# A change to a kernel

A Trainium2 kernel in raw Bass. Each change is traced through the code before it is run; then its result is given, and at the end why.

## The inputs

The reference program's inputs, by name, type and shape:

~~~text
x: float32 [8, 256, 256]
ctx_1024: float32 [8, 120, 256]
L0_attn_Wq: float32 [256, 1024]
L0_attn_Wk: float32 [256, 1024]
L0_attn_Wv: float32 [256, 1024]
L0_attn_Wo: float32 [1024, 256]
L0_attn_bo: float32 [256]
L0_xattn_Wq: float32 [256, 256]
L0_xattn_Wk: float32 [256, 256]
L0_xattn_Wv: float32 [256, 256]
L0_xattn_gru_wih: float32 [768, 256]
L0_xattn_gru_whh: float32 [768, 256]
L0_xattn_gru_bih: float32 [768]
L0_xattn_gru_bhh: float32 [768]
L0_xattn_slot_norm_w: float32 [256]
L0_xattn_input_norm_w: float32 [256]
L0_ffn_gate_w: float32 [256, 8]
L0_ffn_gate_b: float32 [8]
L0_ffn_sh_w1: float32 [256, 1024]
L0_ffn_sh_b1: float32 [1024]
L0_ffn_sh_w2: float32 [1024, 256]
L0_ffn_sh_b2: float32 [256]
L0_ffn_ew1: float32 [8, 256, 1024]
L0_ffn_eb1: float32 [8, 1024]
L0_ffn_ew2: float32 [8, 1024, 256]
L0_ffn_eb2: float32 [8, 256]
~~~

## The kernel

This version passes the check below. Parts that the changes do not touch are left out, as marked.

~~~python
from contextlib import ExitStack
import concourse.bass as bass
from concourse import mybir
F32 = mybir.dt.float32
F16 = mybir.dt.float16
BF16 = mybir.dt.bfloat16
U32 = mybir.dt.uint32
ALU = mybir.AluOpType
ACT = mybir.ActivationFunctionType
AX = mybir.AxisListType.X
ds = bass.ds
P = 128
WS = 64.0
LN_EPS = 1e-5
RMS_EPS = 1e-6
SUM_EPS = 1e-6
TOP_EPS = 1e-9
class Stage:
    def __init__(self, nc, ctx, name, steps=("done",), unit=1, ahead=1):
        self.sem = ctx.enter_context(nc.semaphore(name))
        self.steps, self.unit, self.ahead = list(steps), unit, ahead
        if ahead:
            nc.gpsimd.sem_inc(self.sem, unit * len(self.steps) * ahead)
    def did(self, step, instruction):
        assert step in self.steps
        instruction.then_inc(self.sem, self.unit)
    def at(self, item, step=None):
        i = len(self.steps) - 1 if step is None else self.steps.index(step)
        return item * (self.unit * len(self.steps)) + self.unit * (len(self.steps) * self.ahead + i + 1)
def need(engine, stage, item, step=None):
    value = stage.at(item, step)
    if isinstance(value, int) and value <= 0:
        return
    engine.wait_ge(stage.sem, value)
def settle(engine, spare):
    engine.sem_inc(spare, 1)
def three_passes(pe, out, pairs, **kw):
    products = [(w[i], a[j]) for w, a in pairs for i, j in ((0, 0), (0, 1), (1, 0))]
    for n, (w, a) in enumerate(products):
        last = pe.matmul(out, w, a, start=n == 0, stop=n == len(products) - 1, **kw)
    return last
def decoder_layer(nc, a, out):
    PE, SC, VE, PO, SY = nc.tensor, nc.scalar, nc.vector, nc.gpsimd, nc.sync
    NB, S, D = a["x"].shape
    M = a["ctx_1024"].shape[1]
    INNER = a["L0_attn_Wq"].shape[1]
    HD = 64
    E, _, I = a["L0_ffn_ew1"].shape
    T = NB * S
    NT, DC, IC = T // P, D // P, I // P
    PAIRS = INNER // P
    G3 = 3 * D
    GT = 512
    NG = T // GT
    BG = GT // S
    ITERS = 3
    TG = GT // P
    NTILE = 2 * T // P + E - 1
    SCALE = float(HD) ** -0.5
    XSCALE = float(D) ** -0.5
    top = ExitStack()
    with top:
        def sb(ctx, name, shape, dt=F32):
            return ctx.enter_context(nc.sbuf_tensor(name, shape, dt))
        ps = top.enter_context(nc.psum_tensor("ps", [P, 8, 512], F32))
        def stage(ctx, name, *steps, unit=1, ahead=1):
            return Stage(nc, ctx, name, steps or ("done",), unit, ahead)
        spare = {e: top.enter_context(nc.semaphore(f"spare_{k}")) for e, k in ((SC, "sc"), (VE, "ve"))}
# ... lines 69 to 71 left out
        mask = sb(top, "mask", [P, P], BF16)
        identb = sb(top, "identb", [P, P], BF16)
# ... lines 74 to 77 left out
        xT = [sb(top, f"xT{i}", [P, DC, T], F16) for i in range(2)]
        idx0 = sb(top, "idx0", [P, 2, NT], mybir.dt.int32)
        top_w = sb(top, "top_w", [P, 2, NT])
        tile_e = sb(top, "tile_e", [P, NTILE], mybir.dt.int32)
        mid = top.enter_context(ExitStack())
        rows_x = nc.dram_tensor("rows_x", [NTILE * P, D], F32, kind="Internal").ap()
        rows_y = nc.dram_tensor("rows_y", [NTILE * P, D], F32, kind="Internal").ap()
# ... lines 85 to 105 left out
        constv.did("mask", VE.tensor_copy(mask[:, :], maskf[:, :]))
        constv.did("identb", VE.tensor_copy(identb[:, :], ident[:, :]))
        constv.did("iota", VE.tensor_copy(iota[:, :], iotai[:, :]))
        def cut(v, hi, lo, src, chain, names, scale=WS):
            chain.did(names[0], v.tensor_scalar(hi, src, scale, None, ALU.mult))
            return chain, names[1], (lambda: v.scalar_tensor_tensor(lo, src, scale, hi, ALU.mult, ALU.subtract))
        with ExitStack() as c:
# ... lines 113 to 120 left out
            prob = sb(c, "prob", [P, 2, 384])
            pT = sb(c, "pT", [P, 2, 384])
            oT = [sb(c, f"oT{i}", [P, PAIRS, S], F16) for i in range(2)]
            mx = sb(c, "mx", [P, 2, 2])
            nmx = sb(c, "nmx", [P, 2, 2])
# ... lines 126 to 134 left out
            ld_bo = stage(c, "ld_bo", unit=16)
            w_cut = stage(c, "w_cut", "hi", "lo")
            x_tr = stage(c, "x_tr", ahead=2)
            x_hi = stage(c, "x_hi", ahead=2)
            x_lo = stage(c, "x_lo", ahead=2)
            bo_add = stage(c, "bo_add")
            zero = stage(c, "zero", "qpad", "oT_hi", "oT_lo")
# ... lines 142 to 145 left out
            zero.did("qpad", VE.memset(qpad[:, :, :], 0.0))
            srcs = [a[f"L0_attn_W{k}"].rearrange("(c p) n -> p c n", p=P) for k in "qkv"]
            srcs.append(a["L0_attn_Wo"].rearrange("(s p) n -> p s n", p=P))
            for n, src in enumerate(srcs):
                need(SC, w_cut, n - 2)
                st = wst[n % 2]
                dst = st[:, :, :] if n < 3 else st[:, :, :].rearrange("p c n -> p (c n)").rearrange(
                    "p (s n) -> p s n", s=PAIRS)
                SC.dma_start(dst, src).then_inc(ld_w[n % 2].sem, 16)
            for n in range(4):
                need(VE, ld_w[n % 2], n // 2)
                st = wst[n % 2]
                if n < 3:
                    hi, lo, src = wqkv[0][:, :, n, :], wqkv[1][:, :, n, :], st[:, :, :]
                else:
                    src = st[:, :, :].rearrange("p c n -> p (c n)")
                    hi, lo = (w[:, :, :].rearrange("p s n -> p (s n)") for w in wo)
                w_cut.did("hi", VE.tensor_scalar(hi, src, WS, None, ALU.mult))
                need(VE, w_cut, n, "hi")
                w_cut.did("lo", VE.scalar_tensor_tensor(lo, src, WS, hi, ALU.mult, ALU.subtract))
            need(PO, ld_xs, 0)
            need(PO, ld_bo, 0)
            bo_add.did("done", PO.tensor_tensor(
                xs[:, :, :], xs[:, :, :], bo[:, :].unsqueeze(1).broadcast_to((P, NT, D)), ALU.add))
            need(PE, const, 0, "ident")
            xv = a["x"].rearrange("b (t p) d -> b p t d", p=P)
            with nc.Fori(0, NB // 2) as i:
                for u in range(2):
                    b = i * 2 + u
# ... lines 175 to 179 left out
                    for ch in range(DC):
                        for t in range(S // P):
                            tr = PE.transpose(ps[:, u, ch * S + t * P:ch * S + t * P + P],
                                              xin[u][:, t, ch * P:ch * P + P], ident[:, :])
                    x_tr.did("done", tr)
                    pv = ps[:, u, :].rearrange("p (c t) -> p c t", c=DC)
                    need(SC, x_tr, b)
                    x_hi.did("done", SC.copy(xT[0][:, :, ds(b * S, S)], pv))
                    need(VE, x_hi, b)
                    x_lo.did("done", VE.tensor_tensor(xT[1][:, :, ds(b * S, S)], pv,
                                                      xT[0][:, :, ds(b * S, S)], ALU.subtract))
            qk_mm = stage(c, "qk_mm")
            v_mm = stage(c, "v_mm")
            s_mm = stage(c, "s_mm")
            pt_mm = stage(c, "pt_mm")
            o_mm = stage(c, "o_mm")
            y_mm = stage(c, "y_mm")
            qkv_ev = stage(c, "qkv_ev", "k", "q0", "q1")
            v_ev = stage(c, "v_ev")
            smax = stage(c, "smax", "q0", "q1", "neg")
            expo = stage(c, "expo", "h0q0", "h0q1", "h1q0", "h1q1")
            norm = stage(c, "norm", "recip", "h0q0", "h0q1", "h1q0", "h1q1")
            pt_ev = stage(c, "pt_ev")
            o_ev = stage(c, "o_ev", "hi", "lo")
            ln = stage(c, "ln", "add", "st0", "st1", "ag0", "ag1", "eps", "out0", "out1")
            ln_pow = stage(c, "ln_pow")
            nc.all_engine_barrier()
            def project(n, b, p):
                need(PE, qkv_ev, n - 1)
                need(PE, v_ev, n - 1)
                cols = ds(p * P, P)
                for k in range(2):
                    w = [[wqkv[h][:, ch, k, cols] for h in range(2)] for ch in range(DC)]
                    x = [[xT[h][:, ch, ds(b * S, S)] for h in range(2)] for ch in range(DC)]
                    mm = three_passes(PE, ps[:, 0, k * S:(k + 1) * S], list(zip(w, x)))
                qk_mm.did("done", mm)
                for t in range(S // P):
                    x = [[xT[h][:, ch, ds(b * S + t * P, P)] for h in range(2)] for ch in range(DC)]
                    w = [[wqkv[h][:, ch, 2, cols] for h in range(2)] for ch in range(DC)]
                    mm = three_passes(PE, ps[:, 1, t * P:(t + 1) * P], list(zip(x, w)))
                v_mm.did("done", mm)
            def project_out(n):
                need(SC, qk_mm, n)
                need(SC, s_mm, n - 1)
                qkv_ev.did("k", SC.mul(kT[:, :], ps[:, 0, S:2 * S], 1 / WS))
                for h in range(2):
                    r = slice(HD * h, HD * h + HD)
                    qkv_ev.did(f"q{h}", SC.mul(qpad[r, h, :], ps[r, 0, 0:S], 1 / WS))
            def values_out(n, u):
                need(SC, v_mm, n)
                need(SC, o_mm, n - 2)
                v_ev.did("done", SC.mul(v_sb[u][:, :, :], ps[:, 1, 0:S].rearrange("p (t n) -> p t n", n=P), 1 / WS))
            def scores(m):
                need(PE, qkv_ev, m)
                need(PE, expo, m - 1)
                for h in range(2):
                    for t in range(2):
                        o = ps[:, 2 + h, 0:P] if t == 0 else ps[:, 2 + h, P:3 * P]
                        PE.matmul(o, qpad[:, h, t * P:t * P + P], kT[:, 0:(t + 1) * P], start=True, stop=False)
                        mm = PE.matmul(ps[:, 2 + h, 2 * P * t:2 * P * t + P], identb[:, :], mask[:, :],
                                       start=False, stop=True)
                s_mm.did("done", mm)
            sv = ps[:, 2:4, :]
            def softmax(m):
                need(VE, s_mm, m)
                need(VE, expo, m - 1)
                smax.did("q0", VE.tensor_reduce(mx[:, :, 0:1], sv[:, :, 0:P], AX, ALU.max))
                smax.did("q1", VE.tensor_reduce(mx[:, :, 1:2], sv[:, :, P:3 * P], AX, ALU.max))
                need(VE, smax, m, "q1")
                smax.did("neg", VE.tensor_scalar(nmx[:, :, :], mx[:, :, :], -SCALE, None, ALU.mult))
                need(SC, smax, m)
                need(SC, pt_mm, m - 1)
                need(SC, norm, m - 1)
                for h in range(2):
                    for t in range(2):
                        r = slice(0, P) if t == 0 else slice(P, 3 * P)
                        expo.did(f"h{h}q{t}", SC.activation(prob[:, h, r], sv[:, h, r], ACT.Exp,
                                                            bias=nmx[:, h, t:t + 1], scale=SCALE,
                                                            accum_out=den[:, h, t:t + 1]))
            def normalise(m):
                need(VE, expo, m)
                norm.did("recip", VE.reciprocal(rden[:, :, :], den[:, :, :]))
                need(VE, norm, m, "recip")
                for h in range(2):
                    for t in range(2):
                        r = slice(0, P) if t == 0 else slice(P, 3 * P)
                        norm.did(f"h{h}q{t}", VE.tensor_scalar(prob[:, h, r], prob[:, h, r], rden[:, h, t:t + 1],
                                                               None, ALU.mult))
            def transpose_prob(m):
                need(PE, norm, m)
                need(PE, pt_ev, m - 1)
                for h in range(2):
                    for blk in range(3):
                        mm = PE.transpose(ps[:, 4 + h, blk * P:blk * P + P], prob[:, h, blk * P:blk * P + P],
                                          ident[:, :])
                pt_mm.did("done", mm)
                need(VE, pt_mm, m)
                need(VE, o_mm, m - 1)
                pt_ev.did("done", VE.tensor_copy(pT[:, :, :], ps[:, 4:6, 0:384]))
            def weigh_values(m, u, slot, batch):
                need(PE, pt_ev, m)
                need(PE, v_ev, m)
                need(PE, o_ev, m - 1)
                for t in range(2):
                    for h in range(2):
                        r = slice(HD * h, HD * h + HD)
                        mm = PE.matmul(ps[r, 7, t * P:S], v_sb[u][:, t, r],
                                       pT[:, h, 256 * t:256 + P * t], start=t == 0, stop=t == 1,
                                       skip_group_check=True)
                o_mm.did("done", mm)
                need(VE, o_mm, m)
                need(VE, y_mm, batch - 1)
                hi, lo = (o[:, ds(slot, 1), :].squeeze(1) if not isinstance(slot, int) else o[:, slot, :] for o in oT)
                o_ev.did("hi", VE.tensor_copy(hi, ps[:, 7, 0:S]))
                need(VE, o_ev, m, "hi")
                o_ev.did("lo", VE.tensor_tensor(lo, ps[:, 7, 0:S], hi, ALU.subtract))
            def output_projection(b, last_item):
                need(PE, o_ev, last_item)
                need(PE, ln, b - 1, "add")
                for t in range(2):
                    o = [[oT[h][:, s, t * P:t * P + P] for h in range(2)] for s in range(PAIRS)]
                    w = [[wo[h][:, s, :] for h in range(2)] for s in range(PAIRS)]
                    mm = three_passes(PE, ps[:, 6, t * D:t * D + D], list(zip(o, w)))
                y_mm.did("done", mm)
                need(VE, y_mm, b)
                y = xs[:, ds(b * 2, 2), :] if not isinstance(b, int) else xs[:, 2 * b:2 * b + 2, :]
                tile = [xs[:, b * 2 + t, :] for t in range(2)]
                need(VE, ln, b - 1)
                need(VE, ln_pow, b - 1)
                ln.did("add", VE.scalar_tensor_tensor(y, ps[:, 6, :].rearrange("p (t n) -> p t n", n=D), 1 / WS, y,
                                                      ALU.mult, ALU.add))
                need(VE, ln, b, "add")
                settle(VE, spare[VE])
                for t in range(2):
                    ln.did(f"st{t}", VE.bn_stats(bst[:, t, :], tile[t]))
                need(VE, ln, b, "st1")
                settle(VE, spare[VE])
                for t in range(2):
                    ln.did(f"ag{t}", VE.bn_aggr(mv[:, t, :], bst[:, t, :]))
                need(VE, ln, b, "ag1")
                ln.did("eps", VE.tensor_scalar(ve[:, :].unsqueeze(2), mv[:, :, 1:2], LN_EPS, None, ALU.add))
                need(PO, ln, b, "eps")
                ln_pow.did("done", PO.tensor_tensor(rstd[:, :], ve[:, :], powh[:, 0:2], ALU.pow))
                need(VE, ln_pow, b)
                for t in range(2):
                    ln.did(f"out{t}", VE.tensor_scalar(tile[t], tile[t], mv[:, t, 0:1], rstd[:, t:t + 1],
                                                       ALU.subtract, ALU.mult))
            def step(n, u, b, p, qkv=True, mid=True, pv=True, pv_slot=None, pv_batch=None):
                if mid:
                    scores(n - 1)
                if pv:
                    transpose_prob(n - 2)
                if mid:
                    softmax(n - 1)
                if qkv:
                    project(n, b, p)
                    project_out(n)
                if pv:
                    weigh_values(n - 2, u, pv_slot, pv_batch)
                if qkv:
                    values_out(n, u)
                if mid:
                    normalise(n - 1)
            need(PE, w_cut, 3)
            need(PE, constv, 0)
            need(PE, zero, 0, "qpad")
            need(VE, bo_add, 0)
            need(PE, x_lo, NB - 1)
            def inner(b):
                with nc.Fori(1, PAIRS // 2) as k:
                    for u in range(2):
                        step(b * PAIRS + k * 2 + u, u, b, k * 2 + u, pv_slot=k * 2 + (u - 2), pv_batch=b)
            step(0, 0, 0, 0, mid=False, pv=False)
            step(1, 1, 0, 1, pv=False)
            inner(0)
            with nc.Fori(1, NB) as b:
                for u in range(2):
                    step(b * PAIRS + u, u, b, u, pv_slot=PAIRS - 2 + u, pv_batch=b - 1)
                output_projection(b - 1, b * PAIRS - 1)
                inner(b)
            N = NB * PAIRS
            step(N, 0, None, None, qkv=False, pv_slot=PAIRS - 2, pv_batch=NB - 1)
            step(N + 1, 1, None, None, qkv=False, mid=False, pv_slot=PAIRS - 1, pv_batch=NB - 1)
            output_projection(NB - 1, N - 1)
            nc.all_engine_barrier()
        slots = sb(mid, "slots", [P, DC, T])
        with ExitStack() as c:
            whh = [sb(c, f"whh{i}", [P, DC, G3], F16) for i in range(2)]
            vw = [sb(c, f"vw{i}", [P, NB, G3], F16) for i in range(2)]
            kq = [sb(c, f"kq{i}", [P, DC, NB * M], F16) for i in range(2)]
            b_tz = sb(c, "b_tz", [P, 6])
            bih = sb(c, "bih", [P, 6])
            bhh = sb(c, "bhh", [P, 6])
            with ExitStack() as q:
# ... lines 374 to 378 left out
                wb = sb(q, "wb", [P, DC, G3])
                ctxt = sb(q, "ctxt", [P, NB, D])
                pnT = sb(q, "pnT", [P, DC, NB * M])
                kqf = sb(q, "kqf", [P, NB * M])
                vwf = sb(q, "vwf", [P, G3])
                sqc = sb(q, "sqc", [P, D])
                ssc = sb(q, "ssc", [P, NB])
                rc = sb(q, "rc", [P, NB])
                nw = sb(q, "nw", [P, 2, DC])
                snw = sb(q, "snw", [P, DC])
# ... lines 389 to 408 left out
                def after(engine):
                    need(engine, line, count[0] - 1)
                def made(ins):
                    line.did("done", ins)
                    count[0] += 1
                def run(engine, make):
                    after(engine)
                    made(make())
                run(VE, lambda: VE.tensor_tensor(b_tz[:, :], bih[:, :], bhh[:, :], ALU.add))
                run(VE, lambda: VE.tensor_scalar(b_tz[:, :], b_tz[:, :], 0.5, None, ALU.mult))
                run(VE, lambda: VE.tensor_scalar(bhh[:, :], bhh[:, :], 0.5, None, ALU.mult))
                run(VE, lambda: VE.tensor_scalar(snw[:, :], nw[:, 1, :], XSCALE * WS, None, ALU.mult))
                for b in range(NB):
                    run(SC, lambda: SC.activation(sqc[0:M, :], ctxt[0:M, b, :], ACT.Square,
                                                  accum_out=ssc[0:M, b:b + 1]))
                run(VE, lambda: VE.tensor_scalar(ssc[0:M, :], ssc[0:M, :], 1.0 / D, RMS_EPS, ALU.mult, ALU.add))
                run(PO, lambda: PO.tensor_tensor(rc[0:M, :], ssc[0:M, :], powh[0:M, 0:NB], ALU.pow))
                run(VE, lambda: VE.tensor_tensor(ctxt[0:M, :, :], ctxt[0:M, :, :],
                                                 rc[0:M, :].unsqueeze(2).broadcast_to((M, NB, D)), ALU.mult))
                for ch in range(DC):
                    after(PE)
                    for b in range(NB):
                        tr = PE.transpose(ps[:, b // 4, (b % 4) * M:(b % 4) * M + M],
                                          ctxt[0:M, b, ch * P:ch * P + P], ident[0:M, 0:M])
# ... lines 433 to 436 left out
                    for w, wt in ((wn[0], wihT), (wn[1], whhT)):
# ... lines 438 to 442 left out
                        run(VE, lambda: VE.tensor_copy(wt[:, ch, :].rearrange("p (k m) -> p k m", k=2),
                                                       ps[:, 0:2, 0:3 * P]))
                run(VE, lambda: VE.tensor_scalar(whh[0][:, :, :], whhT[:, :, :], WS, None, ALU.mult))
                run(VE, lambda: VE.scalar_tensor_tensor(whh[1][:, :, :], whhT[:, :, :], WS, whh[0][:, :, :],
                                                        ALU.mult, ALU.subtract))
# ... lines 448 to 518 left out
            nc.all_engine_barrier()
            def cols(g):
                return ds(g * GT, GT)
            def attend(n, u, g, written):
# ... lines 523 to 531 left out
                A_ve.did("lo", VE.tensor_tensor(lo[:, :, :], src, hi[:, :, :], ALU.subtract))
# ... lines 533 to 623 left out
                yield
            def gate(n, u, g, bank, chunk, hidden, update):
                jobs = []
                if hidden:
# ... lines 628 to 684 left out
            NSTEP = ITERS * NG
            def pair(n, g0, nxt, last=False):
                gru(n, 0, g0, attend(n + 1, 1, g0 + 1, 2 * (n + 1 - NG) + 1))
                gru(n + 1, 1, g0 + 1, iter(()) if last else attend(n + 2, 0, nxt, 2 * (n + 2 - NG) + 1))
# ... lines 689 to 695 left out
        with ExitStack() as c:
# ... lines 697 to 707 left out
            both, before, cnt = (sb(c, k, [P, NT, E]) for k in ("both", "before", "cnt"))
# ... lines 709 to 711 left out
            slot = sb(c, "slot", [P, 2, NT])
# ... lines 713 to 733 left out
            gcut.did("hi", VE.tensor_scalar(gwh[0][:, :, :], gw[:, :, :], WS, None, ALU.mult))
            need(VE, gcut, 0, "hi")
            gcut.did("lo", VE.scalar_tensor_tensor(gwh[1][:, :, :], gw[:, :, :], WS, gwh[0][:, :, :], ALU.mult,
                                                   ALU.subtract))
# ... lines 738 to 740 left out
            def bc(t, n=E):
                return t.unsqueeze(2).broadcast_to((P, t.shape[1], n))
            class Line:
                def __init__(self, start):
                    self.start, self.k = start, 0
                def run(self, engine, make, alone=False):
                    engine.wait_ge(line.sem, self.start + self.k + 1)
                    if alone:
                        settle(engine, spare[engine])
                    self.k += 1
                    line.did("done", make())
            def last_of(f, n):
                for t in range(n):
                    ins = f(t)
                return ins
            def second_norm(g):
# ... lines 757 to 759 left out
                run(SC, lambda: SC.copy(stg[:, :, :], slots[:, :, cols(g)]))
                def back():
                    for t in range(TG):
                        for ch in range(DC):
                            tr = PE.transpose(ps[:, t // 2, (t % 2) * D + ch * P:(t % 2) * D + ch * P + P],
                                              stg[:, ch, t * P:t * P + P], ident[:, :])
                    return tr
# ... lines 767 to 775 left out
                def forth():
                    for ch in range(DC):
                        for t in range(TG):
                            tr = PE.transpose(ps[:, 2 + ch, t * P:t * P + P], y[:, t, ch * P:ch * P + P], ident[:, :])
                    return tr
# ... lines 781 to 784 left out
                def gates():
                    for t in range(TG):
                        x = [[xT[h][:, ch, ds(g * GT + t * P, P)] for h in range(2)] for ch in range(DC)]
                        w = [[gwh[h][:, ch, :] for h in range(2)] for ch in range(DC)]
                        mm = three_passes(PE, ps[:, 4, t * E:t * E + E], list(zip(x, w)))
                    return mm
# ... lines 791 to 813 left out
            def counts():
                rhs = both[:, :, :].rearrange("p t e -> p (t e)")
                PE.matmul(ps[:, 0, 0:P], tri[:, :], rhs, start=True, stop=True)
                return PE.matmul(ps[:, 1, 0:P], ones[:, :], rhs, start=True, stop=True)
# ... lines 818 to 854 left out
        with ExitStack() as c:
# ... lines 856 to 863 left out
            def half(t, k, n, dt=F16):
                v = t[:, :] if t.dtype == dt else t[:, :].bitcast(dt)
                return v[:, k * n:(k + 1) * n]
# ... lines 867 to 893 left out
            SY.dma_start(b1s[:, :], a["L0_ffn_sh_b1"].rearrange("(c p) -> p c", p=P),
                         allow_slow_non_contiguous=True).then_inc(ld_b.sem, 16)
            SY.dma_start(b2s[:, :], a["L0_ffn_sh_b2"].rearrange("(o d) -> o d", o=1).broadcast_to((P, D))).then_inc(
                ld_b.sem, 16)
            SY.dma_start(b1e[:, :, :].rearrange("p e c -> p (e c)"),
                         a["L0_ffn_eb1"].rearrange("e (c p) -> p (e c)", p=P),
                         allow_slow_non_contiguous=True).then_inc(ld_b.sem, 16)
            def piece_of(w1, w2, j):
                if j < DC:
                    return w1.rearrange("(c p) n -> p c n", p=P)[:, j, :]
                j -= DC
                return w2.rearrange("(c p) n -> p c n", p=P)[:, j * IC // 2:(j + 1) * IC // 2, :]
            def fetch(q, j, w1, w2):
                if not isinstance(q, int):
                    need(SY, cut_p, (q - 2) * 4 + j)
                dst = piece[j][:, :] if j < DC else piece[j][:, :].rearrange("p (c n) -> p c n", n=D)
                SY.dma_start(dst, piece_of(w1, w2, j)).then_inc(ld_p[j].sem, 16)
            def cut_piece(q, j, st, item, hi, lo):
                need(VE, ld_p[j], q)
                src = piece[j][:, :]
                st.did("hi", VE.tensor_scalar(hi, src, WS, None, ALU.mult))
                need(VE, st, item, "hi")
                st.did("lo", VE.scalar_tensor_tensor(lo, src, WS, hi, ALU.mult, ALU.subtract))
            def fetch_expert(e):
                for j in range(4):
                    fetch(e + 1, j, a["L0_ffn_ew1"][e], a["L0_ffn_ew2"][e])
            def cut_expert(e, j):
                flat = [[w[i][:, e, :, :].rearrange("p c n -> p (c n)") for i in range(2)] for w in (e1, e2)]
                hi, lo = (v[:, (j % 2) * I:(j % 2 + 1) * I] for v in flat[j // 2])
                cut_piece(e + 1, j, cut_p, e * 4 + j, hi, lo)
            for j in range(4):
                fetch(0, j, a["L0_ffn_sh_w1"], a["L0_ffn_sh_w2"])
            for j in range(4):
                k = j // 2 * 2
                hi, lo = (half(sw, 2 * (k + i) + j % 2, I) for i in range(2))
                cut_piece(0, j, cut_s, j, hi, lo)
            need(PE, cut_s, 3)
            need(SY, cut_s, 3)
            need(SC, ld_b, 2)
            need(VE, ld_b, 2)
            def shared(g):
                def up(k):
                    m = g * IC + k
                    need(PE, H_g, m - 2, "gelu")
                    w = [[s1c[h][:, ch, k * P:k * P + P] for h in range(2)] for ch in range(DC)]
                    x = [[xT[h][:, ch, cols(g)] for h in range(2)] for ch in range(DC)]
                    H_pe.did("done", three_passes(PE, ps[:, k % 2, :], list(zip(w, x))))
                    need(SC, H_pe, m)
                    need(SC, H_lo, m - 2)
                    H_g.did("gelu", SC.activation(hf[k % 2], ps[:, k % 2, :], ACT.Gelu_apprx_tanh,
                                                  bias=b1s[:, k:k + 1], scale=1 / WS))
                    need(SC, H_g, m, "gelu")
                    need(SC, O_pe, g if k >= 2 else g - 1, f"{(k - 2) % IC}")
                    H_g.did("hi", SC.copy(hh[k % 2][0], hf[k % 2]))
                    need(VE, H_g, m, "hi")
                    H_lo.did("done", VE.tensor_tensor(hh[k % 2][1], hf[k % 2], hh[k % 2][0], ALU.subtract))
                    cut_expert(g * 2 + k // 4, k % 4)
                def down(k):
                    m = g * IC + k
                    need(PE, H_lo, m)
                    if k == 0:
                        need(PE, O_ev, g - 1)
                    for t in range(TG):
                        o = ps[:, 4 + t, 0:D]
                        for n_, (i, j) in enumerate(((0, 0), (0, 1), (1, 0))):
                            mm = PE.matmul(o, hh[k % 2][i][:, t * P:t * P + P], s2c[j][:, k, :],
                                           start=k == 0 and n_ == 0, stop=k == IC - 1 and n_ == 2)
                    O_pe.did(f"{k}", mm)
# ... lines 962 to 967 left out
                down(IC - 1)
                x = xs[:, ds(g * TG, TG), :]
                O_ev.did("base", VE.scalar_tensor_tensor(x, x, 2.0, b2s[:, :].unsqueeze(1).broadcast_to((P, TG, D)),
                                                         ALU.mult, ALU.add))
                need(VE, O_pe, g)
                need(VE, O_ev, g, "base")
                O_ev.did("acc", VE.scalar_tensor_tensor(x, ps[:, 4:8, 0:D], 1 / WS, x, ALU.mult, ALU.add))
            need(VE, scat, 2 * NT - 1)
            with nc.Fori(0, NG) as g:
# ... lines 977 to 979 left out
            ld_b2 = stage(c, "ld_b2", unit=16)
            T_pe = stage(c, "T_pe", ahead=3)
            T_hi = stage(c, "T_hi", ahead=2)
            T_lo = stage(c, "T_lo", ahead=2)
            U_pe = stage(c, "U_pe", "0", "1", ahead=3)
            U_z = stage(c, "U_z", "0", "1", ahead=3)
            U_g = stage(c, "U_g", "g0", "g1", "hi", ahead=3)
            U_lo = stage(c, "U_lo", ahead=2)
            D_pe = stage(c, "D_pe", ahead=3)
            D_ev = stage(c, "D_ev", ahead=3)
            nc.all_engine_barrier()
            SY.dma_start(b2e, a["L0_ffn_eb2"].rearrange("(o e) d -> o e d", o=1).broadcast_to((P, E, D))).then_inc(
# ... lines 992 to 995 left out
            def load_rows(i, u):
                need(SY, T_pe, i - 2)
                SY.dma_start(xg[u], rx[i]).then_inc(X_ld[u].sem, 16)
            def turn(i, u, half_i):
                need(PE, X_ld[u], half_i)
                need(PE, T_lo, i - 1)
                for ch in range(DC):
                    mm = PE.transpose(ps[:, 7, ch * P:ch * P + P], xg[u][:, ch * P:ch * P + P], ident[:, :])
                T_pe.did("done", mm)
                pv = ps[:, 7, 0:D].rearrange("p (c t) -> p c t", c=DC)
                need(SC, T_pe, i)
                need(SC, U_pe, i - 2)
                T_hi.did("done", SC.copy(xgT[u][0], pv))
                need(VE, T_hi, i)
                T_lo.did("done", VE.tensor_tensor(xgT[u][1], pv, xgT[u][0], ALU.subtract))
            def front(i, u):
                te = PE.value_load(tile_e[0:1, ds(i, 1)], min_val=0, max_val=E - 1)
                need(PE, T_lo, i)
                for q in range(2):
                    need(PE, U_z, i - 2, str(q))
                    for k in range(4 * q, 4 * q + 4):
                        w = [[e1[h][:, ds(te, 1), ch, k * P:k * P + P].squeeze(1) for h in range(2)]
                             for ch in range(DC)]
                        x = [[xgT[u][h][:, ch, :] for h in range(2)] for ch in range(DC)]
                        mm = three_passes(PE, ps[:, 2 * u + q, (k % 4) * P:(k % 4) * P + P], list(zip(w, x)))
                    U_pe.did(str(q), mm)
                tv = VE.value_load(tile_e[0:1, ds(i, 1)], min_val=0, max_val=E - 1)
                for q in range(2):
                    z = zf[:, q * GT:(q + 1) * GT]
                    need(VE, U_pe, i, str(q))
                    need(VE, U_lo, i - 1)
                    bias = b1e[:, ds(tv, 1), 4 * q:4 * q + 4].squeeze(1).unsqueeze(2).broadcast_to((P, 4, P))
                    U_z.did(str(q), VE.scalar_tensor_tensor(z.rearrange("p (k t) -> p k t", k=4),
                                                            ps[:, 2 * u + q, :].rearrange("p (k t) -> p k t", k=4),
                                                            1 / WS, bias, ALU.mult, ALU.add))
                    need(SC, U_z, i, str(q))
                    U_g.did(f"g{q}", SC.activation(z, z, ACT.Gelu_apprx_tanh))
                zz = zf.rearrange("p (k t) -> p k t", k=IC)
                need(SC, U_g, i, "g1")
                need(SC, D_pe, i - 2)
                U_g.did("hi", SC.copy(he[u][0], zz))
                need(VE, U_g, i)
                U_lo.did("done", VE.tensor_tensor(he[u][1], zz, he[u][0], ALU.subtract))
            def back(i, u, half_i):
                te = PE.value_load(tile_e[0:1, ds(i, 1)], min_val=0, max_val=E - 1)
                need(PE, U_lo, i)
                need(PE, D_ev, i - 2)
                h = [[he[u][j][:, k, :] for j in range(2)] for k in range(IC)]
                w = [[e2[j][:, ds(te, 1), k, :].squeeze(1) for j in range(2)] for k in range(IC)]
                D_pe.did("done", three_passes(PE, ps[:, 4 + u, 0:D], list(zip(h, w))))
                tv = VE.value_load(tile_e[0:1, ds(i, 1)], min_val=0, max_val=E - 1)
                need(VE, D_pe, i)
                need(VE, Y_st[u], half_i - 1)
                D_ev.did("done", VE.scalar_tensor_tensor(yo[u][:, :], ps[:, 4 + u, 0:D], 1 / WS,
                                                         b2e[:, ds(tv, 1), :].squeeze(1), ALU.mult, ALU.add))
                need(SY, D_ev, i)
                SY.dma_start(ry[i], yo[u][:, :]).then_inc(Y_st[u].sem, 16)
            need(PE, cut_p, 4 * E - 1)
            load_rows(0, 0)
            load_rows(1, 1)
            turn(0, 0, 0)
            front(0, 0)
            turn(1, 1, 0)
            def expert_step(i, u, half_i):
                load_rows(i + 2, u)
                front(i + 1, 1 - u)
                turn(i + 2, u, half_i + 1)
                back(i, u, half_i)
            with nc.Fori(0, NTILE // 2 - 1) as h:
                expert_step(h * 2, 0, h)
                expert_step(h * 2 + 1, 1, h)
            i = NTILE - 3
            expert_step(i, 0, i // 2)
            front(i + 2, 0)
            back(i + 1, 1, i // 2)
            back(i + 2, 0, i // 2 + 1)
            gat = [stage(c, f"gat{k}", unit=16, ahead=0) for k in range(4)]
            C_ve = stage(c, "C_ve")
            nc.all_engine_barrier()
            need(PO, Y_st[0], NTILE // 2)
            need(PO, Y_st[1], NTILE // 2 - 1)
            for n in range(2 * NT):
                t, k = n // 2, n % 2
                buf = piece[n % 4][:, 0:D]
                need(PO, C_ve, n - 4)
# ... lines 1081 to 1084 left out
                need(VE, C_ve, n - 1)
                C_ve.did("done", VE.scalar_tensor_tensor(xs[:, t, :], buf, top_w[:, k, t:t + 1], xs[:, t, :],
                                                         ALU.mult, ALU.add))
            nc.all_engine_barrier()
        with ExitStack() as c:
# ... lines 1090 to 1094 left out
            f_ve = stage(c, "f_ve", "st", "ag")
            f_v1 = stage(c, "f_v1", "pow0", "eps")
            f_po = stage(c, "f_po")
            f_out = stage(c, "f_out")
# ... lines 1099 to 1105 left out
            need(VE, f_ve, NT - 1)
            f_v1.did("eps", VE.tensor_scalar(ve3[:, :].unsqueeze(2), mv3[:, :, 1:2], LN_EPS, None, ALU.add))
            need(PO, f_v1, 0)
            f_po.did("done", PO.tensor_tensor(rs3[:, :], ve3[:, :], p3[:, :], ALU.pow))
            need(VE, f_po, 0)
            ov = out.rearrange("b (t p) d -> p (b t) d", p=P)
            for t in range(NT):
                f_out.did("done", VE.tensor_scalar(xs[:, t, :], xs[:, t, :], mv3[:, t, 0:1], rs3[:, t:t + 1],
                                                   ALU.subtract, ALU.mult))
                if t % 4 == 3:
                    need(SY, f_out, t)
                    SY.dma_start(ov[:, t - 3:t + 1, :], xs[:, t - 3:t + 1, :]).then_inc(stored.sem, 16)
            need(SY, stored, NT // 4 - 1)
NORM_STEPS = 14
_INS = ['x', 'ctx_1024', 'L0_attn_Wq', 'L0_attn_Wk', 'L0_attn_Wv', 'L0_attn_Wo', 'L0_attn_bo',
# ... lines 1121 to 1124 left out
_OUT = ((8, 256, 256), 'float32')
def kernel(**inputs):
# ... lines 1127 to 1131 left out
    for name in _INS:
        v = _np.ascontiguousarray(inputs[name])
        arrays[f"in_{name}"] = v
        args[name] = nc.dram_tensor(f"in_{name}", v.shape, mybir.dt.from_np(v.dtype), kind="ExternalInput").ap()
    out = nc.dram_tensor("out_0", _OUT[0], mybir.dt.from_np(_np.dtype(_OUT[1])), kind="ExternalOutput").ap()
    decoder_layer(nc, args, out)
    r = _run(nc, [arrays], core_ids=[0])
    return r.results[0]["out_0"]
~~~

## The check

Each version is built for the chip and then run in the instruction-level simulator with its race detector on. The run must end, and the outputs must be finite and agree with the reference within bounds. A version can fail by a data race, a semaphore race, a deadlock, NaN or inf, wrong values, a read of memory that it has not written, or a refusal by the build. The simulator fills memory that was never written with NaN and refuses most reads of bytes that still belong to an earlier tile.

## Change 1, to the kernel above

~~~diff
--- before.py
+++ after.py
@@ -201,23 +201,24 @@
             norm = stage(c, "norm", "recip", "h0q0", "h0q1", "h1q0", "h1q1")
             pt_ev = stage(c, "pt_ev")
             o_ev = stage(c, "o_ev", "hi", "lo")
-            ln = stage(c, "ln", "add", "st0", "st1", "ag0", "ag1", "eps", "out0", "out1")
+            ln = stage(c, "ln", "add", "st0", "st1", "ag0", "ag1", "eps", "out0", "out1", ahead=2)
             ln_pow = stage(c, "ln_pow")
             nc.all_engine_barrier()
-            def project(n, b, p):
+            def project(n, b, p, y_read):
+                cols = ds(p * P, P)
+                need(PE, v_ev, n - 1)
+                for t in range(S // P):
+                    x = [[xT[h][:, ch, ds(b * S + t * P, P)] for h in range(2)] for ch in range(DC)]
+                    w = [[wqkv[h][:, ch, 2, cols] for h in range(2)] for ch in range(DC)]
+                    mm = three_passes(PE, ps[:, 1, t * P:(t + 1) * P], list(zip(x, w)))
+                v_mm.did("done", mm)
                 need(PE, qkv_ev, n - 1)
-                need(PE, v_ev, n - 1)
-                cols = ds(p * P, P)
+                need(PE, ln, y_read, "add")
                 for k in range(2):
                     w = [[wqkv[h][:, ch, k, cols] for h in range(2)] for ch in range(DC)]
                     x = [[xT[h][:, ch, ds(b * S, S)] for h in range(2)] for ch in range(DC)]
                     mm = three_passes(PE, ps[:, 0, k * S:(k + 1) * S], list(zip(w, x)))
                 qk_mm.did("done", mm)
-                for t in range(S // P):
-                    x = [[xT[h][:, ch, ds(b * S + t * P, P)] for h in range(2)] for ch in range(DC)]
-                    w = [[wqkv[h][:, ch, 2, cols] for h in range(2)] for ch in range(DC)]
-                    mm = three_passes(PE, ps[:, 1, t * P:(t + 1) * P], list(zip(x, w)))
-                v_mm.did("done", mm)
             def project_out(n):
                 need(SC, qk_mm, n)
                 need(SC, s_mm, n - 1)
@@ -226,31 +227,36 @@
                     r = slice(HD * h, HD * h + HD)
                     qkv_ev.did(f"q{h}", SC.mul(qpad[r, h, :], ps[r, 0, 0:S], 1 / WS))
             def values_out(n, u):
-                need(SC, v_mm, n)
-                need(SC, o_mm, n - 2)
-                v_ev.did("done", SC.mul(v_sb[u][:, :, :], ps[:, 1, 0:S].rearrange("p (t n) -> p t n", n=P), 1 / WS))
-            def scores(m):
+                need(VE, v_mm, n)
+                need(VE, o_mm, n - 2)
+                v_ev.did("done", VE.tensor_scalar(v_sb[u][:, :, :], ps[:, 1, 0:S].rearrange("p (t n) -> p t n", n=P),
+                                                  1 / WS, None, ALU.mult))
+            def scores(m, u):
                 need(PE, qkv_ev, m)
-                need(PE, expo, m - 1)
+                need(PE, expo, m - 2)
+                bank = (2, 6)[u]
                 for h in range(2):
                     for t in range(2):
-                        o = ps[:, 2 + h, 0:P] if t == 0 else ps[:, 2 + h, P:3 * P]
+                        o = ps[:, bank + h, 0:P] if t == 0 else ps[:, bank + h, P:3 * P]
                         PE.matmul(o, qpad[:, h, t * P:t * P + P], kT[:, 0:(t + 1) * P], start=True, stop=False)
-                        mm = PE.matmul(ps[:, 2 + h, 2 * P * t:2 * P * t + P], identb[:, :], mask[:, :],
+                        mm = PE.matmul(ps[:, bank + h, 2 * P * t:2 * P * t + P], identb[:, :], mask[:, :],
                                        start=False, stop=True)
                 s_mm.did("done", mm)
-            sv = ps[:, 2:4, :]
-            def softmax(m):
+            def maxima(m, u):
+                sv = ps[:, 2:4, :] if u == 0 else ps[:, 6:8, :]
                 need(VE, s_mm, m)
                 need(VE, expo, m - 1)
                 smax.did("q0", VE.tensor_reduce(mx[:, :, 0:1], sv[:, :, 0:P], AX, ALU.max))
                 smax.did("q1", VE.tensor_reduce(mx[:, :, 1:2], sv[:, :, P:3 * P], AX, ALU.max))
                 need(VE, smax, m, "q1")
                 smax.did("neg", VE.tensor_scalar(nmx[:, :, :], mx[:, :, :], -SCALE, None, ALU.mult))
-                need(SC, smax, m)
-                need(SC, pt_mm, m - 1)
-                need(SC, norm, m - 1)
-                for h in range(2):
+            def exponentials(m, u, h):
+                sv = ps[:, 2:4, :] if u == 0 else ps[:, 6:8, :]
+                if h == 0:
+                    need(SC, smax, m)
+                    need(SC, pt_mm, m - 1)
+                    need(SC, norm, m - 1)
+                if True:
                     for t in range(2):
                         r = slice(0, P) if t == 0 else slice(P, 3 * P)
                         expo.did(f"h{h}q{t}", SC.activation(prob[:, h, r], sv[:, h, r], ACT.Exp,
@@ -268,6 +274,7 @@
             def transpose_prob(m):
                 need(PE, norm, m)
                 need(PE, pt_ev, m - 1)
+                need(PE, o_ev, m - 1)
                 for h in range(2):
                     for blk in range(3):
                         mm = PE.transpose(ps[:, 4 + h, blk * P:blk * P + P], prob[:, h, blk * P:blk * P + P],
@@ -280,33 +287,32 @@
                 need(PE, pt_ev, m)
                 need(PE, v_ev, m)
                 need(PE, o_ev, m - 1)
-                for t in range(2):
+                for t, key, cols_ in ((0, 0, 0), (1, 0, P), (1, 1, 2 * P)):
                     for h in range(2):
                         r = slice(HD * h, HD * h + HD)
-                        mm = PE.matmul(ps[r, 7, t * P:S], v_sb[u][:, t, r],
-                                       pT[:, h, 256 * t:256 + P * t], start=t == 0, stop=t == 1,
-                                       skip_group_check=True)
+                        mm = PE.matmul(ps[r, 4 + t, 384:512], v_sb[u][:, key, r], pT[:, h, cols_:cols_ + P],
+                                       start=key == 0, stop=key == t, skip_group_check=True)
                 o_mm.did("done", mm)
                 need(VE, o_mm, m)
                 need(VE, y_mm, batch - 1)
-                hi, lo = (o[:, ds(slot, 1), :].squeeze(1) if not isinstance(slot, int) else o[:, slot, :] for o in oT)
-                o_ev.did("hi", VE.tensor_copy(hi, ps[:, 7, 0:S]))
+                hi, lo = (o[:, slot, :].rearrange("p (t q) -> p t q", t=2) for o in oT)
+                o_ev.did("hi", VE.tensor_copy(hi, ps[:, 4:6, 384:512]))
                 need(VE, o_ev, m, "hi")
-                o_ev.did("lo", VE.tensor_tensor(lo, ps[:, 7, 0:S], hi, ALU.subtract))
-            def output_projection(b, last_item):
+                o_ev.did("lo", VE.tensor_tensor(lo, ps[:, 4:6, 384:512], hi, ALU.subtract))
+            def output_projection(b, last_item, projected):
                 need(PE, o_ev, last_item)
-                need(PE, ln, b - 1, "add")
+                need(PE, qkv_ev, projected)
                 for t in range(2):
                     o = [[oT[h][:, s, t * P:t * P + P] for h in range(2)] for s in range(PAIRS)]
                     w = [[wo[h][:, s, :] for h in range(2)] for s in range(PAIRS)]
-                    mm = three_passes(PE, ps[:, 6, t * D:t * D + D], list(zip(o, w)))
+                    mm = three_passes(PE, ps[:, 0, t * D:t * D + D], list(zip(o, w)))
                 y_mm.did("done", mm)
                 need(VE, y_mm, b)
                 y = xs[:, ds(b * 2, 2), :] if not isinstance(b, int) else xs[:, 2 * b:2 * b + 2, :]
                 tile = [xs[:, b * 2 + t, :] for t in range(2)]
                 need(VE, ln, b - 1)
                 need(VE, ln_pow, b - 1)
-                ln.did("add", VE.scalar_tensor_tensor(y, ps[:, 6, :].rearrange("p (t n) -> p t n", n=D), 1 / WS, y,
+                ln.did("add", VE.scalar_tensor_tensor(y, ps[:, 0, :].rearrange("p (t n) -> p t n", n=D), 1 / WS, y,
                                                       ALU.mult, ALU.add))
                 need(VE, ln, b, "add")
                 settle(VE, spare[VE])
@@ -324,16 +330,20 @@
                 for t in range(2):
                     ln.did(f"out{t}", VE.tensor_scalar(tile[t], tile[t], mv[:, t, 0:1], rstd[:, t:t + 1],
                                                        ALU.subtract, ALU.mult))
-            def step(n, u, b, p, qkv=True, mid=True, pv=True, pv_slot=None, pv_batch=None):
+            def step(n, u, b, p, qkv=True, mid=True, pv=True, pv_slot=None, pv_batch=None, y_read=-1):
                 if mid:
-                    scores(n - 1)
+                    scores(n - 1, 1 - u)
+                    maxima(n - 1, 1 - u)
                 if pv:
                     transpose_prob(n - 2)
+                if qkv:
+                    project(n, b, p, y_read)
                 if mid:
-                    softmax(n - 1)
+                    exponentials(n - 1, 1 - u, 0)
                 if qkv:
-                    project(n, b, p)
                     project_out(n)
+                if mid:
+                    exponentials(n - 1, 1 - u, 1)
                 if pv:
                     weigh_values(n - 2, u, pv_slot, pv_batch)
                 if qkv:
@@ -348,19 +358,19 @@
             def inner(b):
                 with nc.Fori(1, PAIRS // 2) as k:
                     for u in range(2):
-                        step(b * PAIRS + k * 2 + u, u, b, k * 2 + u, pv_slot=k * 2 + (u - 2), pv_batch=b)
+                        step(b * PAIRS + k * 2 + u, u, b, k * 2 + u, pv_slot=k * 2 + (u - 2), pv_batch=b, y_read=b - 1)
             step(0, 0, 0, 0, mid=False, pv=False)
             step(1, 1, 0, 1, pv=False)
             inner(0)
             with nc.Fori(1, NB) as b:
                 for u in range(2):
-                    step(b * PAIRS + u, u, b, u, pv_slot=PAIRS - 2 + u, pv_batch=b - 1)
-                output_projection(b - 1, b * PAIRS - 1)
+                    step(b * PAIRS + u, u, b, u, pv_slot=PAIRS - 2 + u, pv_batch=b - 1, y_read=b - 2)
+                output_projection(b - 1, b * PAIRS - 1, b * PAIRS + 1)
                 inner(b)
             N = NB * PAIRS
             step(N, 0, None, None, qkv=False, pv_slot=PAIRS - 2, pv_batch=NB - 1)
             step(N + 1, 1, None, None, qkv=False, mid=False, pv_slot=PAIRS - 1, pv_batch=NB - 1)
-            output_projection(NB - 1, N - 1)
+            output_projection(NB - 1, N - 1, N - 1)
             nc.all_engine_barrier()
         slots = sb(mid, "slots", [P, DC, T])
         with ExitStack() as c:
@@ -1008,8 +1018,9 @@
                 T_hi.did("done", SC.copy(xgT[u][0], pv))
                 need(VE, T_hi, i)
                 T_lo.did("done", VE.tensor_tensor(xgT[u][1], pv, xgT[u][0], ALU.subtract))
-            def front(i, u):
-                te = PE.value_load(tile_e[0:1, ds(i, 1)], min_val=0, max_val=E - 1)
+            def expert_of(i):
+                return [e.value_load(tile_e[0:1, ds(i, 1)], min_val=0, max_val=E - 1) for e in (PE, VE)]
+            def front(i, u, te, tv):
                 need(PE, T_lo, i)
                 for q in range(2):
                     need(PE, U_z, i - 2, str(q))
@@ -1019,7 +1030,6 @@
                         x = [[xgT[u][h][:, ch, :] for h in range(2)] for ch in range(DC)]
                         mm = three_passes(PE, ps[:, 2 * u + q, (k % 4) * P:(k % 4) * P + P], list(zip(w, x)))
                     U_pe.did(str(q), mm)
-                tv = VE.value_load(tile_e[0:1, ds(i, 1)], min_val=0, max_val=E - 1)
                 for q in range(2):
                     z = zf[:, q * GT:(q + 1) * GT]
                     need(VE, U_pe, i, str(q))
@@ -1036,14 +1046,12 @@
                 U_g.did("hi", SC.copy(he[u][0], zz))
                 need(VE, U_g, i)
                 U_lo.did("done", VE.tensor_tensor(he[u][1], zz, he[u][0], ALU.subtract))
-            def back(i, u, half_i):
-                te = PE.value_load(tile_e[0:1, ds(i, 1)], min_val=0, max_val=E - 1)
+            def back(i, u, half_i, te, tv):
                 need(PE, U_lo, i)
                 need(PE, D_ev, i - 2)
                 h = [[he[u][j][:, k, :] for j in range(2)] for k in range(IC)]
                 w = [[e2[j][:, ds(te, 1), k, :].squeeze(1) for j in range(2)] for k in range(IC)]
                 D_pe.did("done", three_passes(PE, ps[:, 4 + u, 0:D], list(zip(h, w))))
-                tv = VE.value_load(tile_e[0:1, ds(i, 1)], min_val=0, max_val=E - 1)
                 need(VE, D_pe, i)
                 need(VE, Y_st[u], half_i - 1)
                 D_ev.did("done", VE.scalar_tensor_tensor(yo[u][:, :], ps[:, 4 + u, 0:D], 1 / WS,
@@ -1054,21 +1062,23 @@
             load_rows(0, 0)
             load_rows(1, 1)
             turn(0, 0, 0)
-            front(0, 0)
+            front(0, 0, *expert_of(0))
             turn(1, 1, 0)
             def expert_step(i, u, half_i):
+                this, following = expert_of(i), expert_of(i + 1)
                 load_rows(i + 2, u)
-                front(i + 1, 1 - u)
+                front(i + 1, 1 - u, *following)
                 turn(i + 2, u, half_i + 1)
-                back(i, u, half_i)
+                back(i, u, half_i, *this)
             with nc.Fori(0, NTILE // 2 - 1) as h:
                 expert_step(h * 2, 0, h)
                 expert_step(h * 2 + 1, 1, h)
             i = NTILE - 3
             expert_step(i, 0, i // 2)
-            front(i + 2, 0)
-            back(i + 1, 1, i // 2)
-            back(i + 2, 0, i // 2 + 1)
+            this, following = expert_of(i + 1), expert_of(i + 2)
+            front(i + 2, 0, *following)
+            back(i + 1, 1, i // 2, *this)
+            back(i + 2, 0, i // 2 + 1, *following)
             gat = [stage(c, f"gat{k}", unit=16, ahead=0) for k in range(4)]
             C_ve = stage(c, "C_ve")
             nc.all_engine_barrier()
~~~

### Trace

1. The hunks in order.
   - `ln` gets `ahead=2`.
   - `project` does V first (bank 1), then Q/K (bank 0), with a new wait on `ln` "add".
   - `values_out` moves from SC to VE.
   - `scores` takes banks 2-3 or 6-7 by `u`, and waits on `expo` m-2 instead of m-1.
   - `softmax` splits into `maxima` and `exponentials` per head.
   - `transpose_prob` gains a wait on `o_ev`.
   - `weigh_values` writes columns 384:512 of banks 4-5 instead of bank 7, and `oT` is indexed differently.
   - `output_projection` moves from bank 6 to bank 0 and waits on `qkv_ev` instead of `ln` "add".
   - `step` and its calls are reordered.
   - The expert phase hoists `value_load` into `expert_of`.

2. Stage arithmetic for `ln`. There are 8 steps and ahead 2, so the start value is 16. `at(-1,"add")` = -8+16+1 = 9 and `at(-1)` = 16, both met at once. `at(0,"add")` = 17 needs VE's first `ln` increment. All later increments come from VE in program order, so each threshold names one instruction.

3. Does `expo` with m-2 start correctly? `scores(0)` uses item -2: 4·(-2)+4+4 = 0, so `need` returns. `scores(1)`, in the first loop trip with n=2, uses item -1: value 4, equal to the initial count. `scores(2)` waits for 8, which is all four exponentials of item 0. No unreachable value appears.

4. Score banks. Step n calls `scores(n-1, 1 - u)`. For n=1, u=1, item 0 uses bank 2. For n=2, u=0, item 1 uses bank 6. For n=3, item 2 uses bank 2 again. At the end, step N has u=0, so item N-1 (odd) uses banks 6-7. Readers of item m's pair are VE in `maxima` and then SC, which waits on `smax` m. `need(PE, expo, m - 2)` therefore covers both readers before PE rewrites. While SC reads 2-3, PE writes 6-7, and no other printed attention stage uses 6 or 7 now. Single-buffered `mx` and `nmx` are still held by `need(VE, expo, m - 1)`.

5. Is `qpad`/`kT` safe with `project_out` between the two heads? `project_out(n)` waits on `s_mm` n-1 on SC, so the scores reading the old contents are complete. `exponentials` reads only PSUM, `nmx`, `prob` and `den`. The head-0 waits on `pt_mm` and `norm` precede head 1 on the same queue and cover both heads. Increments stay in the order h0q0, h0q1, h1q0, h1q1.

6. PV layout. The `prob` blocks are (query 0,key 0), (query 1,key 0), (query 1,key 1), transposed to `pT` columns 0, 128, 256. The tuples (0,0,0), (1,0,P), (1,1,2P) match. The query index selects bank 4+t. Starts occur for both key-0 entries; stops occur at key==t. For bank 5, head 0 starts on partitions 0-63 and head 1 on 64-127, then key 1 adds. The Trainium skill's PSUM page says a first matmul clears bits over the bank in the quadrants it writes, so head 1's start touches quadrants 2-3 only and leaves head 0's sum. That start clears bits and not data, so the transposed columns 0:384 are not damaged.

7. Can PE and VE meet in banks 4-5? PE writes transposes, VE copies under `pt_mm`; PE writes PV after `need(PE, pt_ev, m)`; VE reads PV after `o_mm` m; the next transposes wait on the added `need(PE, o_ev, m - 1)`, whose default step is "lo", the last read. The chain alternates in full. The first trip, item -1, gives 2·(-1)+2+2 = 2, the initial count.

8. Shapes of the `oT` write. `o[:, slot, :]` is [P,256], rearranged to [P,2,128]; `ps[:, 4:6, 384:512]` is [P,2,128]. Is a register index plus rearrange accepted? `w[i][:, e, :, :].rearrange(...)` in `cut_expert` does this with `e` from a `Fori` variable. Order within `oT` is query block then query, as `output_projection` reads it with `t * P`.

9. `values_out` on VE. PSUM to SBUF `tensor_scalar` with an immediate is legal for VE. `v_sb[u]` is overwritten after `o_mm` n-2; n=0 gives 0 and returns, n=1 gives 1, initially present. Bank 1 is rewritten by PE after `v_ev` n-1. `weigh_values` waits on `v_ev` m, so the reader still has its writer. The dtype declaration of `v_sb` lies in left-out lines, but it is unchanged.

10. Bank 0 shared by Q/K and y. At b=1: steps PAIRS and PAIRS+1 project with y_read=-1; then `output_projection(0)` waits `qkv_ev` PAIRS+1, so SC has finished reading bank 0 (default step "q1"). VE's "add" reads it. `inner(1)` has y_read=0, so the next Q/K waits for 17. At b=2, steps 2·PAIRS and +1 use y_read=0, already met, and `output_projection(1)` follows. The removed wait on `ln` b-1 "add" is implied by the intervening `project`. The final call waits `qkv_ev` N-1; the previous add was awaited in `inner(NB-1)`. Every change of owner is covered.

11. `oT` reuse: `inner(b)` has pv_batch=b and waits `y_mm` b-1; steps b·PAIRS and +1 write slots PAIRS-2 and PAIRS-1 under `y_mm` b-2. The projection waits `o_ev` b·PAIRS-1, produced in step b·PAIRS+1. These agree.

12. Is there a cycle? In step n, PE does scores(n-1), transpose(n-2), V(n), QK(n), PV(n-2). VE does maxima(n-1), pT(n-2), o_ev(n-2), v_ev(n), normalise(n-1). SC does exp h0(n-1), project_out(n), exp h1(n-1). QK(n) needs `v_ev` n-1 and `qkv_ev` n-1, both from step n-1. PV(n-2) needs `pt_ev`, before it on VE. exp h0 needs `smax` n-1 and `pt_mm` n-2, both before QK on their queues. `normalise(n-1)` needs SC's h1, which follows `project_out(n)`, which needs only QK(n). VE's `o_ev` needs PV, which does not need `normalise(n-1)`. At the batch edge, PE's y needs `o_ev` and SC's Q/K evacuation; VE's add needs y; the next QK needs that add. VE, before that add, waits only on that step's exponentials. All edges run forward.

13. Experts. `counts` pairs `both` as [P, NT·E] with 128 columns; NT=16 gives E=8 and NTILE=39. The loop runs i=0..35, then i=36 loads experts 36, 37; the tail loads 37, 38 and uses 38 for both front and back. Each index matches its tile and stays within 0..38. Loads per `expert_step` remain two on PE and two on VE, though two values per engine now live across the step. `tile_e` is not written in the printed expert code, and the preceding barrier stands.

14. Weighing: no fault was found. The riskiest access is y in bank 0 between two Q/K projections; `need(PE, qkv_ev, projected)` and `need(PE, ln, y_read, "add")` close it. Residual doubt is longer register lifetime and left-out declarations. The forecast is a pass.

Verdict before the run: it passes the check (chance of passing: 90 in 100).

### Result

The version passed the check.

## Why change 1 passed

A near version failed with a data race:

~~~text
PsumBankConflict: PSUM bank conflict (core 0): PE WRITE(ps) and the earlier DVE READ(ps) both use PSUM bank 0, partitions 0-31, and nothing orders them: the earlier instruction is DVE instruction #127 and engine PE is only synchronized with DVE instructions through #126.
[cut]
~~~

From that version to this one:

~~~diff
--- before.py
+++ after.py
@@ -205,5 +205,5 @@
             ln_pow = stage(c, "ln_pow")
             nc.all_engine_barrier()
-            def project(n, b, p):
+            def project(n, b, p, y_read):
                 cols = ds(p * P, P)
                 need(PE, v_ev, n - 1)
@@ -214,5 +214,5 @@
                 v_mm.did("done", mm)
                 need(PE, qkv_ev, n - 1)
-                need(PE, ln, b - 2, "add")
+                need(PE, ln, y_read, "add")
                 for k in range(2):
                     w = [[wqkv[h][:, ch, k, cols] for h in range(2)] for ch in range(DC)]
@@ -331,5 +331,5 @@
                     ln.did(f"out{t}", VE.tensor_scalar(tile[t], tile[t], mv[:, t, 0:1], rstd[:, t:t + 1],
                                                        ALU.subtract, ALU.mult))
-            def step(n, u, b, p, qkv=True, mid=True, pv=True, pv_slot=None, pv_batch=None):
+            def step(n, u, b, p, qkv=True, mid=True, pv=True, pv_slot=None, pv_batch=None, y_read=-1):
                 if mid:
                     scores(n - 1, 1 - u)
@@ -338,5 +338,5 @@
                     transpose_prob(n - 2)
                 if qkv:
-                    project(n, b, p)
+                    project(n, b, p, y_read)
                 if mid:
                     exponentials(n - 1, 1 - u, 0)
@@ -359,5 +359,5 @@
                 with nc.Fori(1, PAIRS // 2) as k:
                     for u in range(2):
-                        step(b * PAIRS + k * 2 + u, u, b, k * 2 + u, pv_slot=k * 2 + (u - 2), pv_batch=b)
+                        step(b * PAIRS + k * 2 + u, u, b, k * 2 + u, pv_slot=k * 2 + (u - 2), pv_batch=b, y_read=b - 1)
             step(0, 0, 0, 0, mid=False, pv=False)
             step(1, 1, 0, 1, pv=False)
@@ -365,5 +365,5 @@
             with nc.Fori(1, NB) as b:
                 for u in range(2):
-                    step(b * PAIRS + u, u, b, u, pv_slot=PAIRS - 2 + u, pv_batch=b - 1)
+                    step(b * PAIRS + u, u, b, u, pv_slot=PAIRS - 2 + u, pv_batch=b - 1, y_read=b - 2)
                 output_projection(b - 1, b * PAIRS - 1, b * PAIRS + 1)
                 inner(b)
~~~

The most fragile place is PSUM bank 0, which `output_projection` now shares with the Q/K half of `project`. VE reads y there in `ln.did("add", ...)`, and the next PE write to the bank is a Q/K matmul in `inner(b)`, which is called right after `output_projection(b - 1, ...)`.

The line that holds is `need(PE, ln, y_read, "add")` with `y_read=b - 1` in `inner`. With eight steps and `ahead=2` the count starts at 16. For `inner(1)` the wait is for 17, the first "add" increment, so PE stays off bank 0 until y of batch 0 has been read. The two steps before `output_projection` pass `y_read=b - 2`, because the newest add then is batch b-2's; asking for b-1 there would wait on an add not yet issued.

The near version waited with `need(PE, ln, b - 2, "add")` everywhere. In `inner(1)` that asks for 9, already met at 16. The message reports a PE write and "the earlier DVE READ(ps)" in bank 0 that "nothing orders". It numbers DVE instruction #127 without naming it; the lines that differ change only the wait on "add" ahead of the Q/K matmuls, and with them the version passed, so it is that add, and the write a Q/K matmul. At the first Q/K of `inner(1)`, `need(PE, qkv_ev, n - 1)` waits on SC's increment and does not cover that add.

The deciding rule comes from the message and from the Trainium skill's PSUM page: two engines must not use one bank and quadrant at once. The passing version on a chip: not run.

The trace in hindsight. The forecast was right. Steps 10 and 14 decided it: they named y in bank 0 between two Q/K projections and both waits that close it, including 17 for `inner(1)`.

False words:
- Step 5, "reads only PSUM, `nmx`, `prob` and `den`": the activation reads `sv` and `nmx`; it writes `prob` and, through `accum_out`, `den`.
- Step 12, "both before QK on their queues": true of `pt_mm` on PE; `smax` is on VE, which issues no QK.
- Step 12, "which needs only QK(n)": `project_out(n)` also waits on `s_mm` n-1, as step 5 says; those scores precede QK(n) on PE.
- Step 12, "VE, before that add, waits only on that step's exponentials": VE also waits on `y_mm` b, `ln` b-1 and `ln_pow` b-1 there. The absence of a cycle still follows.

Step 9 left the unseen `v_sb` declaration, and step 14 register lifetime, as doubts; the pass settles both for the build and simulator.

To carry over. When a PSUM bank gains a second user inside a software-pipelined loop, check at each call site which item last read the bank, and that the writer's wait asks for that item and not the one before it.
